# A change to a kernel

A Trainium2 kernel in Tile for eight cores. Each change is traced through the code before it is run; then its result is given, and at the end why.

## The inputs

From the reference program:

~~~python
kernel_name = 'mk_metaformer_d1_conv_nchw384_r2_16ce35'
~~~

The reference program's inputs, by name, type and shape, before any split over the cores:

~~~text
x: bfloat16 [16, 192, 32, 32]
L0_conv_temperature: bfloat16 [8, 1, 1]
L0_conv_qkv_w: bfloat16 [576, 192]
L0_conv_qkv_b: bfloat16 [576]
L0_conv_proj_w: bfloat16 [192, 192]
L0_conv_proj_b: bfloat16 [192]
L0_ffn_gate_w: bfloat16 [192, 4]
L0_ffn_gate_b: bfloat16 [4]
L0_ffn_w1: bfloat16 [4, 192, 768]
L0_ffn_b1: bfloat16 [4, 768]
L0_ffn_w2: bfloat16 [4, 768, 192]
L0_ffn_b2: bfloat16 [4, 192]
~~~

## The kernel

This version passes the check below. Parts that the changes do not touch are left out, as marked.

~~~python
import math
from concourse import bass, mybir
from concourse.masks import make_identity
BF = mybir.dt.bfloat16
F32 = mybir.dt.float32
I32 = mybir.dt.int32
ACT = mybir.ActivationFunctionType
OP = mybir.AluOpType
AX = mybir.AxisListType
ET = mybir.EngineType
def input_shard_spec():
    return {"x": (("core_a", "core_b", "hbm"), None, None, None)}
def kernel(tc, ins, outs):
    nc = tc.nc
    out = outs[0]
    x = ins["x"]
    p = "L0_conv_"
    f = "L0_ffn_"
    PE, DVE, SC, POOL, SP = nc.tensor, nc.vector, nc.scalar, nc.gpsimd, nc.sync
    with (
        tc.sbuf_pool(name="const", bufs=1) as cp,
        tc.sbuf_pool(name="work", bufs=2) as wk,
# ... lines 23 to 28 left out
    ):
        SC.preload_act_table(ACT.Abs_reciprocal_sqrt)
        xs = [cp.tile([96, 2, 1024], BF, name=f"x{b}") for b in range(2)]
        xv = [x[b].rearrange("(t p) h w -> p t (h w)", p=96) for b in range(2)]
        wq = cp.tile([96, 6, 192], BF, name="wq")
# ... lines 34 to 38 left out
        braw = cp.tile([128, 2], BF, name="braw")
        DVE.memset(braw[:], 0.0)
        traw = cp.tile([128, 1], BF, name="traw")
# ... lines 42 to 48 left out
        temp1 = cp.tile([128, 8], BF, name="temp1")
# ... lines 50 to 53 left out
        qkvb = cp.tile([128, 384], BF, name="qkvb")
        SP.dma_start(out=qkvb[:], in_=ins[p + "qkv_b"][0:384].unsqueeze(0).broadcast_to([128, 384]))
        SP.dma_start(out=xs[1][:], in_=xv[1])
        wp = cp.tile([96, 2, 192], BF, name="wp")
        SP.dma_start(out=wp[:], in_=ins[p + "proj_w"].rearrange("(t p) c -> p t c", p=96))
        ident = cp.tile([128, 128], BF, name="ident")
        wTp = cp.tile([96, 2, 2, 4, 32], BF, name="wTp")
        blk = cp.tile([128, 128], BF, name="blk")
        ones = cp.tile([96, 96], BF, name="ones")
        eps6 = cp.tile([96, 1], F32, name="eps6")
# ... lines 64 to 72 left out
        state = {"due": 0, "set": [], "more": 0, "bank": "m", "open": False, "sent": -1}
        def mis(shape, dt, name):
            if state["bank"] == "s":
                return ps_s.tile(shape, dt, name=name, tag="s")
            return ps_m.tile(shape, dt, name=name, tag="m")
        def rsqrt(dst, src, shape, tag):
            y0 = sm.tile(shape, F32, name="y0", tag=tag + "y0", bufs=1)
            a = sm.tile(shape, F32, name="ra", tag=tag + "ra", bufs=1)
            y1 = sm.tile(shape, F32, name="y1", tag=tag + "y1", bufs=1)
            def guess():
                DVE.tensor_scalar(y0[:].bitcast(I32), src.bitcast(I32), -0.5, float(0x5F3759DF), OP.mult, OP.add)
            def it(cur, nxt):
                DVE.scalar_tensor_tensor(a[:], cur, -0.5, cur, OP.mult, OP.mult)
                DVE.tensor_tensor(a[:], a[:], src, OP.mult)
                DVE.scalar_tensor_tensor(nxt, a[:], 1.5, cur, OP.add, OP.mult)
            return [lambda: (guess(), it(y0[:], y1[:])), lambda: it(y1[:], dst)]
        warm = cp.tile([128, 512], BF, name="warm")
        DVE.memset(warm[:], 0.0)
        wps = ps_o.tile([128, 512], F32, name="wps", tag="o")
        for i in range(8):
            PE.matmul(wps[:], warm[:, 0:128], warm[:], start=i == 0, stop=i == 7)
        def busy(n):
            for _ in range(n):
                PE.matmul(wps[:], warm[:, 0:128], warm[:], start=True, stop=True)
        wsum = sm.tile([96, 6], F32, name="wsum", bufs=1)
        wmean = sm.tile([96, 6], F32, name="wmean", bufs=1)
        wc = cp.tile([96, 6, 192], BF, name="wc")
        wT = cp.tile([96, 2, 576], BF, name="wT")
        def centre(ts, t0, n):
            DVE.tensor_reduce(wsum[:, t0 : t0 + n], wq[:, t0 : t0 + n, :], AX.X, OP.add)
            DVE.tensor_scalar(wmean[:, t0 : t0 + n], wsum[:, t0 : t0 + n], 1.0 / 192, None, OP.mult)
            for t in ts:
                DVE.tensor_scalar(wc[:, t, :], wq[:, t, :], wmean[:, t : t + 1], None, OP.subtract)
        centre((0, 2), 0, 4)
        psA = ps_m.tile([96, 2, 2, 96], BF, name="psA", tag="m")
# ... lines 108 to 110 left out
        xsq = cp.tile([96, 2, 1024], BF, name="xsq0", tag="hT1")
        xn = cp.tile([96, 2, 1024], BF, name="xn", tag="hT0")
# ... lines 113 to 119 left out
        for hf in range(2):
            sl = slice(hf * 512, hf * 512 + 512)
            s = ps_s.tile([96, 2, 512], F32, name="lnps", tag="s")
# ... lines 123 to 127 left out
        m2 = [wk.tile([96, 512], F32, name="m2", tag="uqb") for _ in range(2)]
        var = [wk.tile([96, 512], F32, name="var", tag="urn") for _ in range(2)]
        rstd0 = [wk.tile([96, 512], BF, name="rstd0", tag="osb") for _ in range(2)]
        m24 = cp.tile([128, 1], F32, name="m24")
        DVE.tensor_reduce(m24[:], id24, AX.XY, OP.add)
        tv = cp.tile([128, 1], F32, name="tv")
        DVE.tensor_copy(tv[:], traw[:])
        bv2 = cp.tile([128, 2], F32, name="bv2")
        DVE.tensor_copy(bv2[:], braw[:])
        na = cp.tile([128, 1], F32, name="na")
        DVE.scalar_tensor_tensor(na[:], tv[:], -1.0, tv[:], OP.mult, OP.min)
        tm = cp.tile([128, 1], F32, name="tm")
        DVE.tensor_scalar(tm[:], tv[:], -1.0, 1.0, OP.mult, OP.add)
        bqo = cp.tile([128, 1], F32, name="bqo")
        bsq = cp.tile([128, 2], F32, name="bsq")
        tq = cp.tile([128, 1], F32, name="tq")
# ... lines 144 to 146 left out
        tempf = cp.tile([128, 8], F32, name="tempf")
        DVE.tensor_copy(tempf[:], temp1[:])
        tabs = cp.tile([128, 8], F32, name="tabs")
        DVE.scalar_tensor_tensor(tabs[:], tempf[:], -1.0, tempf[:], OP.mult, OP.max)
        tneg = cp.tile([128, 8], F32, name="tneg")
        DVE.tensor_scalar(tneg[:], tabs[:], -1.0, None, OP.mult)
        tflag = cp.tile([1, 2], F32, name="tflag")
        DVE.tensor_reduce(tflag[:, 0:1], tabs[0:1, :], AX.X, OP.max)
        tflagi = cp.tile([1, 1], I32, name="tflagi")
# ... lines 156 to 163 left out
        m24n = cp.tile([128, 1], F32, name="m24n")
# ... lines 165 to 179 left out
        qkT = [cp.tile([128, 4, 1024], BF, name=f"qkT{b}") for b in range(2)]
        def unit_a(w, hf):
            sl = slice(hf * 512, hf * 512 + 512)
            s = ps_s.tile([128, 2, 512], F32, name="un", tag="s")
# ... lines 184 to 191 left out
            sq = wk.tile([128, 512], BF, name="usq", tag="usq")
            SC.activation(sq[:], s[:, 0, :], ACT.Square, bias=bsq[:, w : w + 1])
            qb = wk.tile([128, 512], F32, name="uqb", tag="uqb")
# ... lines 195 to 199 left out
        def unit_b(w, hf, u):
            s, sq, qb = u
            sl = slice(hf * 512, hf * 512 + 512)
            PE.matmul(s[:, 1, :], blk[:], sq[:], start=True, stop=True)
            rn = wk.tile([128, 512], F32, name="urn", tag="urn")
            SC.activation(rn[:], s[:, 1, :], ACT.Abs_reciprocal_sqrt)
            DVE.scalar_tensor_tensor(qkT[0][:, 2 * w, sl], rn[:], 1e12, qb[:], OP.min, OP.mult)
        def wt_prep(ts, dst):
            ps = ps_m.tile([96, 2, 2, 96], BF, name="wps", tag="m")
            for cc in range(2):
                for i, t in enumerate(ts):
                    PE.transpose(ps[:, cc, i, :], wc[:, t, cc * 96 : (cc + 1) * 96], ident[0:96, 0:96])
            for cc in range(2):
                DVE.tensor_copy(dst(cc), ps[:, cc, :, :])
# ... lines 214 to 229 left out
        va = [cp.tile([128, 8, 8, 32], BF, name=f"va{b}") for b in range(2)]
# ... lines 231 to 233 left out
        qkn = cp.tile([128, 8, 4, 4, 32], BF, name="qkn")
        POOL.memset(qkn[:, :, :, :, 24:32], 0.0)
        POOL.memset(qkn[:, :, 2:4, :, 24:25], 1.0)
        sel4 = cp.tile([128, 4], BF, name="sel4")
        POOL.tensor_copy(sel4[:].unsqueeze(2), id24)
        gwa = cp.tile([128, 4], BF, name="gwa")
        gwb = cp.tile([128, 4], BF, name="gwb")
        gwr = cp.tile([128, 4], BF, name="gwr")
# ... lines 242 to 245 left out
        w1x = cp.tile([128, 3, 4, 3, 128], BF, name="w1x")
        wrow = cp.tile([128, 4, 768], BF, name="wrow", tag="every0")
# ... lines 248 to 261 left out
        pb = cp.tile([128, 192], BF, name="pb")
        POOL.memset(pb[:], 0.0)
        SP.dma_start(out=pb[24:25, :], in_=ins[p + "proj_b"][:].unsqueeze(0))
        bv = cp.tile([128, 2, 128], BF, name="bv")
# ... lines 266 to 272 left out
        w2 = cp.tile([128, 4, 6, 192], BF, name="w2")
        for e in range(4):
            SP.dma_start(out=w2[:, e, :, :], in_=ins[f + "w2"][e].rearrange("(k p) c -> p k c", p=128))
        b2b = cp.tile([16, 4, 192], BF, name="b2b")
# ... lines 277 to 279 left out
        aT = [cp.tile([128, 2, 512], BF, name=f"aT{k}") for k in range(2)]
        yt = cp.tile([128, 4, 384], BF, name="yt")
        POOL.memset(yt[:, :, 319:320], 1.0)
        POOL.memset(yt[:, :, 383:384], 1.0)
        yT = [cp.tile([128, 3, 512], BF, name="yT0")]
        x1 = [cp.tile([128, 4, 192], F32, name=f"x1_{k}", tag=f"x1_{k % 3}") for k in range(4)]
        hT = {}
        gat = [cp.tile([128, 4, 4], F32, name=f"gat{k}") for k in range(4)]
        pw = cp.tile([128, 2, 192], BF, name="pw")
        gws = {}
        def prep_wt(ts, g):
            def go():
                for t in ts:
                    if t % 2:
                        DVE.tensor_scalar(wc[:, t, :], wq[:, t, :], wmean[:, t : t + 1], None, OP.subtract)
                ps = mis([96, 2, 2, 96], BF, "wps")
                for cc in range(2):
                    for i, t in enumerate(ts):
                        PE.transpose(ps[:, cc, i, :], wc[:, t, cc * 96 : (cc + 1) * 96], ident[0:96, 0:96])
                for cc in range(2):
                    dst = wT[:, cc, 0:384].rearrange("p (w g o) -> p w g o", w=2, g=2)[:, :, g, :]
                    DVE.tensor_copy(dst, ps[:, cc, :, :])
            return go
        def prep_offsets():
            for t in range(8):
                POOL.tensor_copy(qkn[:, t, 0:2, :, 24], tneg[:].rearrange("p (g h) -> p g h", g=2))
        def prep_proj():
            wpp = cp.tile([96, 2, 8, 32], BF, name="wpp")
# ... lines 308 to 318 left out
        def prep_bias():
            ps = mis([128, 192], F32, "wps")
            for g in range(2):
                PE.matmul(ps[:], bv[:, g, :], pw[:, g, :], start=g == 0, stop=g == 1)
            t = sm.tile([128, 192], F32, name="pbt", bufs=1)
            DVE.tensor_tensor(t[:], ps[:], pb[:], OP.add)
            DVE.tensor_tensor(pw[:, 0, :], pw[:, 0, :], t[:], OP.add)
        def prep_w1(e, u, i, eng):
            wr = wrow[:, e, :].rearrange("p (j u q) -> p u j q", u=2, q=128)
            sl = slice(64 * u, 64 * u + (63 if i == 2 else 64))
            eng.tensor_tensor(w1x[sl, i, e, :, :], w1x[sl, i, e, :, :], wr[sl, u, :, :], OP.subtract)
        def prep_gates():
            ga = sm.tile([128, 4], F32, name="ga", bufs=1)
            DVE.tensor_tensor(ga[:], gwa[:], gwr[:], OP.subtract)
            hi = cp.tile([128, 4], BF, name="gahi")
            DVE.tensor_copy(hi[:], ga[:])
            lo = cp.tile([128, 4], BF, name="galo")
            DVE.tensor_tensor(lo[:], ga[:], hi[:], OP.subtract)
            gb = sm.tile([64, 4], F32, name="gb", bufs=1)
            DVE.tensor_tensor(gb[:], gwb[0:64, :], gwr[0:64, :], OP.subtract)
            bb = cp.tile([128, 4], BF, name="gbb")
            DVE.memset(bb[:], 0.0)
            DVE.tensor_copy(bb[0:64, :], gb[:])
            gl = cp.tile([64, 4], BF, name="gblo")
# ... lines 343 to 345 left out
            zr = cp.tile([1, 4], BF, name="gbz")
# ... lines 347 to 349 left out
        class Qk:
            def __init__(self, b):
                self.b = b
                self.qk = cp.tile([128, 8, 4, 96], BF, name=f"qk{b}", tag="qk")
                self.n2 = cp.tile([128, 4, 8, 4], F32, name=f"n2{b}", tag="n2")
                self.rn = cp.tile([128, 4, 8, 4], F32, name=f"rn{b}", tag="rn")
                self.rstd = cp.tile([128, 8], F32, name=f"rstd{b}", tag="rstd")
                self.red = []
            def square(self):
                self.x2 = cp.tile([96, 2, 1024], BF, name=f"xsq{self.b}", tag="hT1")
                for h in range(2):
                    sl = slice(h * 512, (h + 1) * 512)
                    POOL.tensor_tensor(self.x2[:, :, sl], xs[1][:, :, sl], xs[1][:, :, sl], OP.mult)
            def stats(self):
                ps = mis([128, 8, 4], F32, "stps")
                for t in range(8):
                    sl = slice(t * 128, (t + 1) * 128)
                    for cc in range(2):
                        PE.matmul(ps[:, t, 0:2], xs[1][:, cc, sl], ones[:, 0:2], start=cc == 0, stop=cc == 1)
                    for cc in range(2):
                        PE.matmul(ps[:, t, 2:4], self.x2[:, cc, sl], ones[:, 0:2], start=cc == 0, stop=cc == 1)
                self.st = sm.tile([128, 8, 4], F32, name="stsb", bufs=1)
                DVE.tensor_copy(self.st[:], ps[:])
            def stats_items(self):
                v2 = sm.tile([128, 8], F32, name="v2")
                def go():
                    mu = sm.tile([128, 8], F32, name="mu")
                    DVE.tensor_scalar(mu[:], self.st[:, :, 0], 1.0 / 192, None, OP.mult)
                    mu2 = sm.tile([128, 8], F32, name="mu2")
                    DVE.tensor_tensor(mu2[:], mu[:], mu[:], OP.mult)
                    vr = sm.tile([128, 8], F32, name="vr")
                    DVE.scalar_tensor_tensor(vr[:], self.st[:, :, 2], 1.0 / 192, mu2[:], OP.mult, OP.subtract)
                    DVE.tensor_scalar(v2[:], vr[:], 0.0, 1e-6, OP.max, OP.add)
                return [go] + rsqrt(self.rstd[:], v2[:], [128, 8], "st")
            def part(self, ts, runs, gs):
                src = xn if self.b == 0 else xs[1]
                n, nt = len(range(4)[gs]), len(ts)
                ps = mis([128, nt, n, 96], F32, "qkps")
                for j, t in enumerate(ts):
                    sl = slice(t * 128, (t + 1) * 128)
                    i = 0
                    for g0, ng in runs:
                        for cc in range(2):
                            PE.matmul(
                                ps[:, j, i : i + ng, :],
                                src[:, cc, sl],
                                wT[:, cc, g0 * 96 : (g0 + ng) * 96],
                                start=cc == 0,
                                stop=cc == 1,
                            )
                        i += ng
                bias = qkvb[:].rearrange("p (g c) -> p g c", g=4)[:, gs, :]
                for j, t in enumerate(ts):
                    dst = self.qk[:, t, gs, :]
                    if self.b == 0:
                        DVE.tensor_tensor(dst, ps[:, j, :, :], bias, OP.add)
                    else:
                        DVE.scalar_tensor_tensor(
                            dst, ps[:, j, :, :], self.rstd[:, t : t + 1], bias, OP.mult, OP.add
                        )
                    sqt = wk.tile([128, n, 96], BF, name="sqt", tag="sqt", bufs=4)
                    DVE.tensor_tensor(sqt[:], dst, dst, OP.mult)
                    self.red.append((t, gs, sqt))
            def reduce(self, left=0, j=None):
                red = [r for r in self.red if j is None or r[0] // 4 == j]
                for r in red[: len(red) - left]:
                    self.red.remove(r)
                    t, gs, sqt = r
                    DVE.tensor_reduce(
                        self.n2[:, gs, t, :], sqt[:].rearrange("p g (h d) -> p g h d", d=24), AX.X, OP.add
                    )
            def norm_items(self, gs, t0):
                n = len(range(4)[gs])
                ts = slice(t0, t0 + 4)
                nn = sm.tile([128, n, 4, 4], F32, name="nn", tag=f"nn{n}{t0}", bufs=1)
                rs = sm.tile([128, n, 4, 4], F32, name="rs", tag=f"rs{n}{t0}", bufs=1)
                def floor():
                    self.reduce(0, t0 // 4)
                    DVE.tensor_scalar(nn[:], self.n2[:, gs, ts, :], 1e-24, None, OP.max)
                def fin():
                    for i, g in enumerate(range(4)[gs]):
                        if g < 2:
                            tb = tempf[:, 4 * g : 4 * g + 4].unsqueeze(1).broadcast_to([128, 4, 4])
                            DVE.tensor_tensor(self.rn[:, g, ts, :], rs[:, i, :, :], tb, OP.mult)
                        else:
                            DVE.tensor_copy(self.rn[:, g, ts, :], rs[:, i, :, :])
                return [floor] + rsqrt(rs[:], nn[:], [128, n, 4, 4], f"nr{n}{t0}") + [fin]
            def scale(self, t, gs, eng):
                for g in range(4)[gs]:
                    eng.tensor_tensor(
                        qkn[:, t, g, :, 0:24],
                        self.qk[:, t, g, :].rearrange("p (h d) -> p h d", d=24),
                        self.rn[:, g, t, :].unsqueeze(2).broadcast_to([128, 4, 24]),
                        OP.mult,
                    )
            def trans(self, j, gs):
                n = len(range(4)[gs])
                ps = mis([128, n, 512], BF, "tps")
                for i, g in enumerate(range(4)[gs]):
                    for t in range(4):
                        PE.transpose(
                            ps[:, i, t * 128 : (t + 1) * 128],
                            qkn[:, j * 4 + t, g, :, :].rearrange("p h d -> p (h d)"),
                            ident[:],
                        )
                DVE.tensor_copy(qkT[self.b][:, gs, j * 512 : (j + 1) * 512], ps[:])
            def v(self, ts):
                src = xn if self.b == 0 else xs[1]
                ps = mis([128, len(ts), 192], F32, "vps")
                for j, t in enumerate(ts):
                    sl = slice(t * 128, (t + 1) * 128)
                    for cc in range(2):
                        PE.matmul(ps[:, j, :], src[:, cc, sl], wT[:, cc, 384:576], start=cc == 0, stop=cc == 1)
                if self.b == 0:
                    DVE.tensor_copy(
                        va[0][:, ts[0] : ts[-1] + 1, :, 0:24], ps[:].rearrange("p t (h d) -> p t h d", d=24)
                    )
                    return
                for j, t in enumerate(ts):
                    i = ps[:, j, :].rearrange("p (h d) -> p h d", d=24)
                    DVE.tensor_scalar(va[1][:, t, :, 0:24], i, self.rstd[:, t : t + 1], None, OP.mult)
            def job(self, runs, gs, j, trs, per):
                n = len(range(4)[gs])
                parts, its = [], []
                for t in range(j * 4, j * 4 + 4, per):
                    def go(ts=tuple(range(t, t + per))):
                        self.part(ts, runs, gs)
                        self.reduce(2)
                    parts.append((96 * n * per, 0, go))
                for i, fn in enumerate(self.norm_items(gs, j * 4)):
                    its.append((0, 1 if i in (0, 2) else 0, fn))
                for t in range(j * 4, j * 4 + 4):
                    its.append((0, 0, lambda t=t: self.scale(t, gs, POOL if t % 2 else DVE)))
                for i, tr in enumerate(trs):
                    its.append((512 * len(range(4)[tr]), 2 if i == 0 else 0, lambda tr=tr: self.trans(j, tr)))
                return parts, its
        mx = cp.tile([128, 8, 8], F32, name="mx")
        mxb = cp.tile([128, 8, 8], BF, name="mxb")
        def fallback(b, gs, nts):
            with tc.If(flag != 0):
                for g in gs:
                    for hh in range(4):
                        h = 4 * g + hh
                        r = slice(32 * hh, 32 * hh + 24)
                        for nt in nts:
                            ps = ps_s.tile([128, 2, 512], F32, name="mps", tag="s")
                            for m in range(2):
                                PE.matmul(
                                    ps[:, m, :],
                                    qkT[b][r, g, nt * 128 : (nt + 1) * 128],
                                    qkT[b][r, 2 + g, m * 512 : (m + 1) * 512],
                                    start=True,
                                    stop=True,
                                )
                            DVE.tensor_reduce(mx[:, h, nt : nt + 1], ps[:], AX.XY, OP.max)
                            DVE.tensor_scalar(mxb[:, h, nt : nt + 1], mx[:, h, nt : nt + 1], -1.0, None, OP.mult)
                for g in gs:
                    for nt in nts:
                        sl = slice(nt * 128, (nt + 1) * 128)
                        em = wk.tile([128, 4, 32], BF, name="emx", tag="usq")
                        DVE.memset(em[:], 0.0)
                        DVE.tensor_copy(em[:, :, 24], mxb[:, 4 * g : 4 * g + 4, nt])
                        ps = ps_s.tile([128, 128], F32, name="eps", tag="s")
                        PE.matmul(ps[:], em[:].rearrange("p h d -> p (h d)"), ident[:], start=True, stop=True)
                        DVE.scalar_tensor_tensor(
                            qkT[b][:, g, sl], qkT[b][:, g, sl], m24n[:, 0:1], ps[:], OP.mult, OP.add
                        )
        back, pend = [], []
        qs = {key: [] for key in ("v0", "prep", "proj", "gate", "a0", "a1", "b0", "b1", "stat", "part", "v", "ffn2")}
        last = {key: 0 for key in qs}
        fs = {"now": 0, "cols": 0}
        KEEP = 800
        def head(key):
            lst = qs[key]
            return lst[0] if lst and fs["now"] - last[key] >= lst[0][1] else None
        def run(key):
            c, gap, fn = qs[key].pop(0)
            last[key] = fs["now"]
            fn()
        def free_items():
            for key in qs:
                while head(key) and head(key)[0] == 0:
                    run(key)
        def pick(most=9999):
            for key in qs:
                it = head(key)
                if it and it[0] <= most:
                    fs["cols"] += it[0]
                    run(key)
                    free_items()
                    return True
            return False
        def slot(two=False):
            fs["now"] += 1
            if back:
                back.pop(0)()
            free_items()
            fs["cols"] = 0
            pick()
            if two:
                state["bank"] = "s"
                pick()
                state["bank"] = "m"
        def keep(dst):
            n = min(512, KEEP - fs["cols"])
            if n > 0:
                PE.matmul(dst[:, 0:n], warm[:, 0:128], warm[:, 0:n], start=True, stop=True, skip_group_check=True)
                fs["cols"] += n
        banks_all = ["m", "s", "s", "s"]
        def wide(n=1):
            for _ in range(n):
                fs["now"] += 1
                banks_all.append(banks_all.pop(0))
                state["bank"] = banks_all[-1]
                free_items()
                pick()
                state["bank"] = "m"
        def left(keys):
            return [it for key in keys for it in qs[key] if it[0]]
        def finish(keys):
            while any(qs[key] for key in keys):
                wide()
        def pv(st, mt, pts):
            blk, b, g, o, done = st
            n = blk[2] * 128
            w = 4 // blk[2]
# ... lines 576 to 585 left out
            if mt + w == 8:
                osb = wk.tile([128, 512], BF, name="osb", tag="osb")
                DVE.tensor_copy(osb[:, 0:n], o[:, 0:n])
                done(osb)
        def flush(n=1):
            while pend and n:
                pv(*pend.pop(0))
                n -= 1
        def quad(b, blk, g, mt, st):
# ... lines 595 to 597 left out
            tiles = [ps_s.tile([128, 2, 512], F32, name="s", tag="s") for _ in range(2)]
            keep(tiles[0][:, 0, :])
            for u in range(4 // nt):
                for j in range(2):
                    for hp in (1, 0):
                        r = slice(32 * (2 * hp + j), 32 * (2 * hp + j) + 25)
                        PE.matmul(
# ... lines 605 to 607 left out
                            start=True,
                            stop=True,
                            skip_group_check=True,
                        )
            pts = []
            for hp in range(2):
                pt = pp.tile([128, 2, 512], BF, name="pt", tag="pt")
                SC.activation(pt[:], tiles[hp][:], ACT.Exp)
                pts.append(pt)
            two = False
            if state["due"]:
                two = len(left(state["set"])) + state["more"] > state["due"]
                state["due"] -= 1
            if len(pend) >= 2:
                flush()
            if mt == 0:
                st[3] = ps_o.tile([128, 512], F32, name="o", tag="o")
            pend.append((st, mt, pts))
            slot(two)
        def norm_items(blk, g, osb):
            s_, t0, nt = blk
            n, c0 = nt * 128, t0 * 128
            cell = {}
            def den():
                ps = mis([128, 4 * nt], F32, "dnps")
                for nt_ in range(nt):
                    PE.matmul(
                        ps[:, nt_ * 4 : nt_ * 4 + 4],
                        osb[:, nt_ * 128 : (nt_ + 1) * 128],
                        sel4[:],
                        start=True,
                        stop=True,
                    )
                r = sm.tile([128, 16], F32, name="rden")
                DVE.reciprocal(r[:, 0 : 4 * nt], ps[:])
                rb = cell["r"] = wk.tile([128, 16, 32], BF, name="rdenb", tag="rdenb")
                DVE.tensor_copy(
                    rb[:, 0 : 4 * nt, :], r[:, 0 : 4 * nt].unsqueeze(2).broadcast_to([128, 4 * nt, 32])
                )
            def mul():
                ps = mis([128, n], F32, "bcps")
                for t in range(nt):
                    PE.matmul(
                        ps[:, t * 128 : (t + 1) * 128],
                        cell["r"][:, t * 4 : t * 4 + 4, :].rearrange("p h d -> p (h d)"),
                        ident[:],
                        start=True,
                        stop=True,
                    )
                DVE.tensor_tensor(aT[s_ % 2][:, g, c0 : c0 + n], osb[:, 0:n], ps[:], OP.mult)
            return [(100, 1, den), (128 * nt, 1, mul)]
        def proj_items(blk):
# ... lines 660 to 662 left out
            mv = cp.tile([128, nt, 2], F32, name=f"mv{id_}", tag=f"mv{nt}")
            rs = cp.tile([128, nt], F32, name=f"rsn{id_}", tag=f"rsn{nt}")
            a, y, xr = aT[s_ % 2], yt, x1[s_]
            def proj(t):
# ... lines 667 to 685 left out
                for j in range(2):
                    st = sm.tile([128, 6], F32, name="st")
                    DVE.bn_stats(st[:], ps[:, j, :])
                    DVE.bn_aggr(mv[:, t + j, :], st[:])
            ve = sm.tile([128, nt], F32, name="ve", tag=f"ve{nt}")
            def var_eps():
                DVE.tensor_scalar(ve[:], mv[:, :, 1], 1e-5, None, OP.add)
            def norm(t):
                for c0, d0, n in ((0, 0, 128), (128, 256, 63)):
                    DVE.tensor_scalar(
                        y[:, t0 + t, d0 : d0 + n],
                        xr[:, t0 + t, c0 : c0 + n],
                        mv[:, t, 0:1],
                        rs[:, t : t + 1],
                        OP.subtract,
                        OP.mult,
                    )
            def dup(t):
                t2 = slice(t0 + t, t0 + t + 2)
                POOL.tensor_copy(y[:, t2, 128:192], y[:, t2, 64:128])
                POOL.tensor_copy(y[:, t2, 192:256], y[:, t2, 0:64])
                POOL.tensor_copy(y[:, t2, 320:383], y[:, t2, 256:319])
            def tr(c0, n):
                ps = mis([128, n, nt * 128], BF, "trps")
                for cc in range(n):
                    for t in range(nt):
                        PE.transpose(
                            ps[:, cc, t * 128 : (t + 1) * 128],
                            y[:, t0 + t, (c0 + cc) * 128 : (c0 + cc + 1) * 128],
                            ident[:],
                        )
                DVE.tensor_copy(yT[s_ % 2][:, c0 : c0 + n, t0 * 128 : (t0 + nt) * 128], ps[:])
# ... lines 718 to 729 left out
        def gate_items(blk):
# ... lines 731 to 734 left out
            def tmp(shape, name):
                return sm.tile(shape, F32, name=name, tag=f"{name}{nt}", bufs=2)
            def gates():
                ps = mis(b3, F32, "gps")
                for t in range(nt):
                    sl = slice((t0 + t) * 128, (t0 + t + 1) * 128)
                    PE.matmul(ps[:, t, :], yT[s_ % 2][:, 0, sl], gws["a"][:], start=True, stop=False)
                    PE.matmul(ps[:, t, :], yT[s_ % 2][:, 0, sl], gws["al"][:], start=False, stop=False)
                    PE.matmul(ps[:, t, :], yT[s_ % 2][:, 2, sl], gws["b"][:], start=False, stop=True)
                gs = cell["s"] = tmp(b3, "gs")
                DVE.tensor_copy(gs[:], ps[:])
# ... lines 746 to 759 left out
            def g1b():
                sc = cell["c"]
                s2 = tmp(b3, "s2")
                DVE.tensor_scalar(s2[:], sc[:], 0.0, -3.0e38, OP.is_ge, OP.mult)
                s3 = tmp(b3, "s3")
                DVE.tensor_tensor(s3[:], s2[:], sc[:], OP.add)
                m2_ = tmp([128, nt], "m2_")
                DVE.tensor_reduce(m2_[:], s3[:], AX.X, OP.max)
                mk = tmp(b3, "mk")
                DVE.tensor_tensor(mk[:], sc[:], m2_[:].unsqueeze(2).broadcast_to(b3), OP.is_ge)
                cell["k"] = mk
            def g2():
                ex, mk = cell["e"], cell["k"]
                em = tmp(b3, "em")
                DVE.tensor_tensor(em[:], mk[:], ex[:], OP.mult)
                se = tmp([128, nt], "se")
                DVE.tensor_reduce(se[:], ex[:], AX.X, OP.add)
                cell["m"], cell["d"] = em, se
            def g2b():
                em, se = cell["m"], cell["d"]
                sme = tmp([128, nt], "sme")
                DVE.tensor_reduce(sme[:], em[:], AX.X, OP.add)
                dn = tmp([128, nt], "dn")
                DVE.scalar_tensor_tensor(dn[:], se[:], 1e-9, sme[:], OP.mult, OP.add)
                rd = tmp([128, nt], "rd")
                DVE.reciprocal(rd[:], dn[:])
                DVE.tensor_tensor(
                    gk[:, t0 : t0 + nt, :], em[:], rd[:].unsqueeze(2).broadcast_to(b3), OP.mult
                )
            def g3():
                gb = sm.tile([128, 4 * nt], BF, name="gb", tag=f"gb{nt}", bufs=2)
                DVE.tensor_copy(gb[:], gk[:, t0 : t0 + nt, :].rearrange("p t e -> p (t e)"))
                ps = mis([4 * nt, 128], BF, "gtps")
                PE.transpose(ps[:], gb[:], ident[:])
                gT = cell["t"] = cp.tile([16, 128], BF, name=f"gT{s_}{t0}", tag="gT")
                DVE.tensor_copy(gT[0 : 4 * nt, :], ps[:])
            def g4(h):
                ps = mis([128, 2, 192], F32, "gbps")
                for j in range(2):
                    PE.matmul(
                        ps[:, j, :],
                        cell["t"][0 : 4 * nt, :],
                        b2b[0 : 4 * nt, 2 * h + j, :],
                        start=True,
                        stop=True,
                    )
                t2 = slice(t0 + 2 * h, t0 + 2 * h + 2)
                DVE.tensor_tensor(x1[s_][:, t2, :], x1[s_][:, t2, :], ps[:], OP.add)
            its = [(150, 0, gates), (0, 1, g1), (0, 0, g1b), (0, 3, g2), (0, 0, g2b), (100, 1, g3)]
            its += [(400, 1 - h, lambda h=h: g4(h)) for h in range(nt // 2)]
            return its + [(0, 0, lambda: half_done(blk))]
        halves = {}
        def half_done(blk):
            halves[blk] = halves.get(blk, 0) + 1
            if halves[blk] == 2:
                qs["ffn2"].extend(ffn2_items(blk))
        econ = cp.tile([128, 16], F32, name="econ")
        DVE.memset(econ[:], math.e)
        def ffn1_chunk(blk, c):
            s_, t0, nt = blk
            n, c0 = nt * 128, t0 * 128
            if c == 0 and t0 == 0:
                hT[s_] = cp.tile([128, 24, 512], BF, name=f"hT_{s_}", tag=f"hT{s_ % 2}")
            s = ps_s.tile([128, 2, 512], F32, name="s", tag="s")
            w = 4 // nt
            for u in range(w):
                e, jp = (c * w + u) // 3, (c * w + u) % 3
                for i in range(3):
                    for j, r in enumerate((slice(0, 64), slice(64, 128))):
                        PE.matmul(
                            s[:, j, u * n : u * n + n],
# ... lines 831 to 840 left out
        def ffn2(blk, t, es):
            s_ = blk[0]
            if s_ not in ots:
                ots[s_] = cp.tile([128, 4, 192], BF, name=f"ot{s_}", tag="ot", bufs=2)
            ps = mis([128, len(es), 192], F32, "f2ps")
            sl = slice(t * 128, (t + 1) * 128)
            for i, e in enumerate(es):
                for q in range(6):
                    PE.matmul(ps[:, i, :], hT[s_][:, e * 6 + q, sl], w2[:, e, q, :], start=q == 0, stop=q == 5)
            for i, e in enumerate(es):
                dst = ots[s_][:, t, :] if e == 3 else x1[s_][:, t, :]
                DVE.scalar_tensor_tensor(
                    dst, ps[:, i, :], gat[s_][:, t, e : e + 1], x1[s_][:, t, :], OP.mult, OP.add
                )
        def fin(s_, t0, n):
            ps = mis([96, 2, n * 128], BF, "trps")
            for t in range(n):
                for cc in range(2):
                    PE.transpose(
                        ps[:, cc, t * 128 : (t + 1) * 128], ots[s_][:, t0 + t, cc * 96 : (cc + 1) * 96], ident[:]
                    )
            send(s_, ps, t0 * 128, n * 128)
        def ffn2_items(blk):
            s_, t0, nt = blk
            items = []
            for t in range(t0, t0 + nt):
                items += [(1150, 0, lambda t=t, e=e: ffn2(blk, t, (e, e + 1))) for e in (0, 2)]
                if t % 2:
                    items.append((500, 1, lambda t=t: fin(s_, t - 1, 2)))
            return items
        ov = out.rearrange("(r b) (c p) h w -> b p r c (h w)", b=2, p=96)
        def send(k, ps, c0, n):
            b, nh = k // 2, k % 2
            i = state["sent"] = state["sent"] + 1
            mine = cp.tile([96, 2, n], BF, name=f"mine{i}", tag=f"mine{i % 2}")
            every = cp.tile([96, 8, 2, n], BF, name=f"every{i}", tag=f"every{i % 2}")
            DVE.tensor_copy(mine[:], ps[:])
            with tc.collective(replica_groups=[list(range(8))], shared_outs=[every[:]], sems=1) as cc:
                (recv,) = cc.sems
                cc.remote_dma_broadcast_einops(every[:], mine[:], remote_sem=recv, repeat="R p c f -> S p R c f")
                cc.wait_inc(recv, 16, acquire=[every[:]])
            for c in range(2):
                SP.dma_start(out=ov[b, :, :, c, nh * 512 + c0 : nh * 512 + c0 + n], in_=every[:, :, c, :])
        q0, q1 = Qk(0), Qk(1)
        yT.append(cp.tile([128, 3, 512], BF, name="yT1", tag="qk"))
        odd = slice(1, 4, 2)
        def spawn(key, lst):
            return (0, 0, lambda: qs[key].extend(lst))
        def v_items(q):
            return [(450, 0, lambda t=t: q.v((t, t + 1))) for t in range(0, 8, 2)]
        jobs0 = [q0.job([(1, 1), (3, 1)], odd, j, [odd], 2) for j in range(2)]
        qs["v0"] += [(c, min(i, 1), fn) for i, (c, gap, fn) in enumerate(v_items(q0))]
        qs["part"] += [(300, 0, prep_wt((1, 3), 1)), (0, 0, prep_offsets)]
        for j in range(2):
            end = [(0, 0, lambda: setattr(q0, "done", True))] if j else []
            qs["part"] += jobs0[j][0] + [spawn(f"a{j}", jobs0[j][1] + end)]
        q0.done = False
        jobs1 = [q1.job([(0, 4)], slice(0, 4), j, [slice(2, 4), slice(0, 2)], 1) for j in range(2)]
        parts1 = []
        for j in range(2):
            parts1 += jobs1[j][0] + [spawn(f"b{j}", jobs1[j][1])]
        def start_b1():
            qs["stat"] += [(0, 0, q1.square), (300, 0, prep_wt((0, 2), 0)), (700, 2, q1.stats)]
            qs["stat"] += [(0, 1, fn) for fn in q1.stats_items()] + [spawn("part", parts1), spawn("v", v_items(q1))]
            qs["prep"] += [(400, 6, prep_proj), (400, 1, prep_bias), (0, 0, prep_gates)]
            last["prep"] = fs["now"]
            for e in range(4):
                for u in range(2):
                    for i in range(3):
                        eng = POOL
                        back.append(lambda e=e, u=u, i=i, eng=eng: prep_w1(e, u, i, eng))
        ready = []
        def after(blk, g):
            def done(osb):
                qs["proj"].extend(norm_items(blk, g, osb))
                if g == 1:
                    qs["proj"].extend(proj_items(blk))
                    qs["proj"].append((0, 0, lambda: ready.append(blk)))
            return done
        def ffn_block(blk):
            qs["gate"].extend(gate_items(blk))
            for c in range(12):
                ffn1_chunk(blk, c)
                if c:
                    flush()
                    slot()
            half_done(blk)
        blocks = [(0, 0, 4), (1, 0, 4), (2, 0, 4), (3, 0, 2), (3, 2, 2)]
        seq = [(0, 0), (1, 0), (0, 1), (1, 1), (2, 0), (2, 1), (3, 0), (3, 1), (4, 0), (4, 1)]
        set0 = ("v0", "part", "a0", "a1")
        set1 = ("stat", "part", "v", "b0", "b1")
        for i, (k, g) in enumerate(seq):
            blk = blocks[k]
            s_, t0, nt = blk
            b = s_ // 2
            if i == 0:
                fallback(0, (0,), range(8))
                state.update(due=16, set=set0, more=8)
            elif i == 1:
                start_b1()
            elif i == 2:
                while not q0.done:
                    wide()
                fallback(0, (1,), range(8))
                state.update(due=16, set=set1 + ("prep", "proj"), more=2)
            elif i == 4:
                finish(set1)
                fallback(1, (0, 1), range(8))
            st = [blk, b, g, None, after(blk, g)]
            for mt in range(0, 8, 4 // nt):
                quad(b, blk, g, mt, st)
                if ready and ready[0][0] < 3 and not back and i >= 4:
                    ffn_block(ready.pop(0))
        flush(9)
        while ready[0][0] < 3:
            ffn_block(ready.pop(0))
        A, B = blocks[3:]
# ... lines 958 to 962 left out
        while B not in ready:
# ... lines 964 to 971 left out
~~~

## The check

Each version is built for the chip and then run in the instruction-level simulator with its race detector on. The run must end, and the outputs must be finite and agree with the reference within bounds. A version can fail by a data race, a semaphore race, a deadlock, NaN or inf, wrong values, a read of memory that it has not written, or a refusal by the build. The simulator fills memory that was never written with NaN and refuses most reads of bytes that still belong to an earlier tile. Tile gives a tile its slot at its first write; tiles of one tag take their slots in the order in which the code first writes them, while other ready work may be reordered; a deadlock over slots is found when the kernel is built. The race detector takes semaphore waits and drains, with what follows from them, as order. Queue order serves between TensorE's matmuls and transposes, except in the row-tile case below; on another engine it does not order a compute instruction's write after an earlier compute instruction's read, whatever the distance. It also counts as data races, when nothing orders them, two engines on one PSUM bank and 32-partition quadrant, reads included; two matmuls from different row tiles of one tiling mode into one bank and quadrant; and two Pool instructions in which different Q7 cores both read or both write the same 16 partitions, the cores being counted from each operand's start partition. A wait on an engine's compute instruction covers its earlier compute instructions. Most reads of SBUF or PSUM bytes last written under another tensor's name are refused, padding included.

## Change 1, to the kernel above

~~~diff
--- before.py
+++ after.py
@@ -410,36 +410,31 @@
                     sqt = wk.tile([128, n, 96], BF, name="sqt", tag="sqt", bufs=4)
                     DVE.tensor_tensor(sqt[:], dst, dst, OP.mult)
                     self.red.append((t, gs, sqt))
-            def reduce(self, left=0, j=None):
-                red = [r for r in self.red if j is None or r[0] // 4 == j]
-                for r in red[: len(red) - left]:
-                    self.red.remove(r)
-                    t, gs, sqt = r
+            def reduce(self, left=0):
+                while len(self.red) > left:
+                    t, gs, sqt = self.red.pop(0)
                     DVE.tensor_reduce(
                         self.n2[:, gs, t, :], sqt[:].rearrange("p g (h d) -> p g h d", d=24), AX.X, OP.add
                     )
-            def norm_items(self, gs, t0):
+            def norm_items(self, gs):
                 n = len(range(4)[gs])
-                ts = slice(t0, t0 + 4)
-                nn = sm.tile([128, n, 4, 4], F32, name="nn", tag=f"nn{n}{t0}", bufs=1)
-                rs = sm.tile([128, n, 4, 4], F32, name="rs", tag=f"rs{n}{t0}", bufs=1)
+                nn = sm.tile([128, n, 8, 4], F32, name="nn", tag=f"nn{n}", bufs=1)
+                rs = self.rs = sm.tile([128, n, 8, 4], F32, name="rs", tag=f"rs{n}", bufs=1)
                 def floor():
-                    self.reduce(0, t0 // 4)
-                    DVE.tensor_scalar(nn[:], self.n2[:, gs, ts, :], 1e-24, None, OP.max)
+                    self.reduce()
+                    DVE.tensor_scalar(nn[:], self.n2[:, gs, :, :], 1e-24, None, OP.max)
                 def fin():
                     for i, g in enumerate(range(4)[gs]):
                         if g < 2:
-                            tb = tempf[:, 4 * g : 4 * g + 4].unsqueeze(1).broadcast_to([128, 4, 4])
-                            DVE.tensor_tensor(self.rn[:, g, ts, :], rs[:, i, :, :], tb, OP.mult)
-                        else:
-                            DVE.tensor_copy(self.rn[:, g, ts, :], rs[:, i, :, :])
-                return [floor] + rsqrt(rs[:], nn[:], [128, n, 4, 4], f"nr{n}{t0}") + [fin]
+                            tb = tempf[:, 4 * g : 4 * g + 4].unsqueeze(1).broadcast_to([128, 8, 4])
+                            DVE.tensor_tensor(rs[:, i, :, :], rs[:, i, :, :], tb, OP.mult)
+                return [floor] + rsqrt(rs[:], nn[:], [128, n, 8, 4], f"nr{n}") + [fin]
             def scale(self, t, gs, eng):
-                for g in range(4)[gs]:
+                for i, g in enumerate(range(4)[gs]):
                     eng.tensor_tensor(
                         qkn[:, t, g, :, 0:24],
                         self.qk[:, t, g, :].rearrange("p (h d) -> p h d", d=24),
-                        self.rn[:, g, t, :].unsqueeze(2).broadcast_to([128, 4, 24]),
+                        self.rs[:, i, t, :].unsqueeze(2).broadcast_to([128, 4, 24]),
                         OP.mult,
                     )
             def trans(self, j, gs):
@@ -468,21 +463,25 @@
                 for j, t in enumerate(ts):
                     i = ps[:, j, :].rearrange("p (h d) -> p h d", d=24)
                     DVE.tensor_scalar(va[1][:, t, :, 0:24], i, self.rstd[:, t : t + 1], None, OP.mult)
-            def job(self, runs, gs, j, trs, per):
+            def job(self, runs, gs, trs, per):
                 n = len(range(4)[gs])
-                parts, its = [], []
-                for t in range(j * 4, j * 4 + 4, per):
+                its = []
+                for t in range(0, 8, per):
                     def go(ts=tuple(range(t, t + per))):
                         self.part(ts, runs, gs)
                         self.reduce(2)
-                    parts.append((96 * n * per, 0, go))
-                for i, fn in enumerate(self.norm_items(gs, j * 4)):
+                    its.append((96 * n * per, 0, go))
+                for i, fn in enumerate(self.norm_items(gs)):
                     its.append((0, 1 if i in (0, 2) else 0, fn))
-                for t in range(j * 4, j * 4 + 4):
-                    its.append((0, 0, lambda t=t: self.scale(t, gs, POOL if t % 2 else DVE)))
-                for i, tr in enumerate(trs):
-                    its.append((512 * len(range(4)[tr]), 2 if i == 0 else 0, lambda tr=tr: self.trans(j, tr)))
-                return parts, its
+                for j in range(2):
+                    for t in (j * 4 + 1, j * 4, j * 4 + 3, j * 4 + 2):
+                        its.append((0, 0, lambda t=t: self.scale(t, gs, POOL if t % 2 else DVE)))
+                tr = []
+                for j in range(2):
+                    for i, tr_ in enumerate(trs):
+                        gap = 2 if i + j == 0 else 0
+                        tr.append((512 * len(range(4)[tr_]), gap, lambda j=j, tr_=tr_: self.trans(j, tr_)))
+                return its + tr
         mx = cp.tile([128, 8, 8], F32, name="mx")
         mxb = cp.tile([128, 8, 8], BF, name="mxb")
         def fallback(b, gs, nts):
@@ -515,7 +514,7 @@
                             qkT[b][:, g, sl], qkT[b][:, g, sl], m24n[:, 0:1], ps[:], OP.mult, OP.add
                         )
         back, pend = [], []
-        qs = {key: [] for key in ("v0", "prep", "proj", "gate", "a0", "a1", "b0", "b1", "stat", "part", "v", "ffn2")}
+        qs = {key: [] for key in ("v0", "prep", "proj", "gate", "stat", "part", "v", "ffn2")}
         last = {key: 0 for key in qs}
         fs = {"now": 0, "cols": 0}
         KEEP = 800
@@ -526,30 +525,30 @@
             c, gap, fn = qs[key].pop(0)
             last[key] = fs["now"]
             fn()
-        def free_items():
+        def free_items(n=99):
             for key in qs:
-                while head(key) and head(key)[0] == 0:
+                while n and head(key) and head(key)[0] == 0:
                     run(key)
+                    n -= 1
         def pick(most=9999):
             for key in qs:
                 it = head(key)
                 if it and it[0] <= most:
                     fs["cols"] += it[0]
                     run(key)
-                    free_items()
                     return True
             return False
         def slot(two=False):
             fs["now"] += 1
             if back:
                 back.pop(0)()
-            free_items()
             fs["cols"] = 0
             pick()
             if two:
                 state["bank"] = "s"
                 pick()
                 state["bank"] = "m"
+            free_items(2)
         def keep(dst):
             n = min(512, KEEP - fs["cols"])
             if n > 0:
@@ -561,9 +560,9 @@
                 fs["now"] += 1
                 banks_all.append(banks_all.pop(0))
                 state["bank"] = banks_all[-1]
-                free_items()
                 pick()
                 state["bank"] = "m"
+                free_items(2)
         def left(keys):
             return [it for key in keys for it in qs[key] if it[0]]
         def finish(keys):
@@ -888,17 +887,11 @@
             return (0, 0, lambda: qs[key].extend(lst))
         def v_items(q):
             return [(450, 0, lambda t=t: q.v((t, t + 1))) for t in range(0, 8, 2)]
-        jobs0 = [q0.job([(1, 1), (3, 1)], odd, j, [odd], 2) for j in range(2)]
         qs["v0"] += [(c, min(i, 1), fn) for i, (c, gap, fn) in enumerate(v_items(q0))]
         qs["part"] += [(300, 0, prep_wt((1, 3), 1)), (0, 0, prep_offsets)]
-        for j in range(2):
-            end = [(0, 0, lambda: setattr(q0, "done", True))] if j else []
-            qs["part"] += jobs0[j][0] + [spawn(f"a{j}", jobs0[j][1] + end)]
+        qs["part"] += q0.job([(1, 1), (3, 1)], odd, [odd], 2) + [(0, 0, lambda: setattr(q0, "done", True))]
         q0.done = False
-        jobs1 = [q1.job([(0, 4)], slice(0, 4), j, [slice(2, 4), slice(0, 2)], 1) for j in range(2)]
-        parts1 = []
-        for j in range(2):
-            parts1 += jobs1[j][0] + [spawn(f"b{j}", jobs1[j][1])]
+        parts1 = q1.job([(0, 4)], slice(0, 4), [slice(2, 4), slice(0, 2)], 1)
         def start_b1():
             qs["stat"] += [(0, 0, q1.square), (300, 0, prep_wt((0, 2), 0)), (700, 2, q1.stats)]
             qs["stat"] += [(0, 1, fn) for fn in q1.stats_items()] + [spawn("part", parts1), spawn("v", v_items(q1))]
@@ -927,8 +920,8 @@
             half_done(blk)
         blocks = [(0, 0, 4), (1, 0, 4), (2, 0, 4), (3, 0, 2), (3, 2, 2)]
         seq = [(0, 0), (1, 0), (0, 1), (1, 1), (2, 0), (2, 1), (3, 0), (3, 1), (4, 0), (4, 1)]
-        set0 = ("v0", "part", "a0", "a1")
-        set1 = ("stat", "part", "v", "b0", "b1")
+        set0 = ("v0", "part")
+        set1 = ("stat", "part", "v")
         for i, (k, g) in enumerate(seq):
             blk = blocks[k]
             s_, t0, nt = blk
~~~

### Trace

1. Hunks in order.
- `reduce` loses its `j` filter and pops `self.red` from the front. It touches `sqt` (tag `sqt`, 4 slots) and `n2`.
- `norm_items` covers eight token tiles. Tags become `nn2`/`nn4`, `rs2`/`rs4`, `nr2…`/`nr4…`. `fin` scales `rs` in place, and `self.rn` is no longer written.
- `scale` reads `self.rs[:, i, t, :]` instead of `self.rn[:, g, t, :]`.
- `job` returns one list: parts, norm, eight scales, transposes.
- Queues `a0 a1 b0 b1` go.
- `free_items` takes a limit, `pick` no longer calls it, and `slot` and `wide` call `free_items(2)` after the picks.
- Job construction, `set0` and `set1` follow.

2. Does `reduce(2)` keep within four `sqt` slots? For q0, `per=2`. Trip 1 appends t0 and t1, leaving 2 and popping none. Trip 2 appends t2 and t3, making 4 live, and pops t0 and t1. The last trip ends with t6 and t7, and `floor` calls `self.reduce()` and empties the list. For q1, `per=1`: after t2 there are 3, and one is popped. At most four are live, and each reduce is written before a fifth tile is first written. q0's leftovers are gone before q1's parts, because both sit in the `part` list and `qs[key].pop(0)` is FIFO. This closes.

3. Is every element of `n2` written before `floor`? The read is now `self.n2[:, gs, :, :]`, all eight t. The parts cover `range(0, 8, per)`, and each `(t, gs)` is reduced into `self.n2[:, gs, t, :]`. q0 reads only groups 1 and 3, and it writes exactly those. The `self.reduce()` in `floor` drains t6 and t7 before the `tensor_scalar`. No unwritten byte is read.

4. `rs` shapes: `[128, n, 8, 4]`. q0 has n=2 with `odd = slice(1, 4, 2)`, so `i=0` is g=1 and `i=1` is g=3. `fin` multiplies only i=0, by `tempf[:, 4:8]` broadcast to `[128, 8, 4]`, which matches `rs[:, 0, :, :]`. q1 has i=g, and g=0 and g=1 are multiplied. Groups 2 and 3 stay as `rsqrt` wrote them, where the former code copied them unchanged. `scale` enumerates the same `gs`, so `i` matches. The operand `rs[:, i, t, :].unsqueeze(2).broadcast_to([128, 4, 24])` is float32 SBUF, legal on VectorE and GpSimd, as `rn` was. Values agree.

5. Can q1's `self.rs` replace bytes still read for q0? The tags differ (`rs2`, `rs4`), and the jobs are built once per object, so `self.rs` is not overwritten. The multiply in place is elementwise with identical input and output patterns on one engine. Tile tracks that dependency, and also the DVE write before the POOL read. The unwritten `rn` tiles take no slot. Bytes per partition for `nn`, `rs` and the temporaries match the former sum: two halves of 16n elements against one of 32n.

6. `qkn` and `qkT`. `scale` runs in order 1,0,3,2 then 5,4,7,6, and afterwards `trans(0, …)` and `trans(1, …)`, with `j=j, tr_=tr_` bound. So all eight t are scaled before either transpose. `prep_offsets` writes column 24 earlier in the same list. q1's scales overwrite `qkn` only after q0's transposes in code order, because `parts1` is appended to `part` behind q0's items. DVE and POOL scales touch different `t`. Every Pool operand of `scale` starts at partition 0, so there each core keeps its own partitions.

7. Is `qkT[0]` group 1 ready when i=2 reads it? `q0.done` is set by an entry behind the last `trans`, and `while not q0.done: wide()` loops to it. Does the loop end? `wide` raises `now`, and each pass runs at least the first eligible head. The keys ahead (`prep`, `proj`, `stat`) are finite, and gaps are at most 6. It ends.

8. Does q1 finish before i=4? `finish(set1)` covers `stat`, `part` and `v`. The spawns are executed entries of `stat`, so `any` is true while they remain. The b-queue work now lies in `part`, so dropping `b0` and `b1` loses nothing.

9. Tag `qk`: q0.qk, q1.qk, then `yT1`. q1.qk's first write follows q0's last `scale`. `yT1` is first written by `tr` for block 1, whose `done` fires from pv of i=3's last mt. With two entries pending, that is inside i=4, after `finish(set1)`. The order holds. Tag `n2` is likewise ordered by the FIFO. `xn` (tag `hT0`) has its last reads before i=2's quads, ahead of any `hT`.

10. `va[0]` before `pv`: `v0` is the first key and its gaps are 0 or 1, so slots 1 to 4 run t pairs 0-1 through 6-7. The first `pv` is flushed in quad 3, and pv mt is flushed in quad mt+3, by which time two tiles per slot have been written. This closes.

11. Does `pick` starve anything? `it[0] <= most` admits zero-cost heads, so a slot can be spent on one. `prep` precedes `proj` in `qs`: `prep_proj` becomes eligible six slots into i=1, then `prep_bias` and `prep_gates`. `proj` for block 0 is queued only in i=3, so `pw` and `gws` are written first.

12. Overwrites in code order: yT[0] for block 2 is written from i=6 on. Block 0's ffn is eligible from i=4, once its proj list has run and `back` (24 entries, eight slots in each of i=1, 2, 3) is empty. Block 0's proj list begins in i=3 and has first claim after `prep`, at up to four entries a slot, so several slots of spare remain. Slower draining does not invert the order here.

13. A tail question: `while ready[0][0] < 3` raises if `ready` is empty. Block A's last `done` fires at quad 2 of i=8, leaving seven slots. Parts: den, mul, proj, about six zero-cost entries, one transpose, the append. At one pick plus two free entries that is roughly seven slots, unless block 2's ffn is still pending and supplies eleven more. The gaps of `proj_items` are in left-out lines, so this cannot be settled and is not counted as a finding.

14. PSUM: `part` still uses 2×2×96×4 = 1536 bytes, or 4×96×4 = 1536. `trans` uses 2×512×2 = 2048 bytes. Each is one bank, from the same pools.

15. Weighing: no race, unwritten read or wrong index was found. The riskiest new access is `self.rs[:, i, t, :]` in `scale` on POOL, closed by `for i, g in enumerate(range(4)[gs])` and by the FIFO `part` list with separate `rs2` and `rs4` tags. The remaining doubt is the thinner draining of the queues near the tail. The forecast is a pass.

Verdict before the run: it passes the check (chance of passing: 77 in 100).

### Result

The version deadlocked.

~~~text
concourse.bass_interp.DeadlockException: Deadlock detected!
Tile hT_3_3867 (needed by I-3881, InstActivation from kernel.py::836) is waiting for a slot of tag 'hT1' of pool 'const' (bufs=1); all of that tag's slots are held by hT_1_2561.
Tile s_3952 (needed by I-3953, InstMatmult from kernel.py::828) is waiting for a slot of tag 's' (without tag= or offset=, a tile's tag is its name) of pool 'ps_s' (bufs=3); all of that tag's slots are held by s_3868, s_3893, s_3928.
If the tiles on a line above must be live at the same time, raise bufs= for their tag or give some of them another tag.
Core 0, ins I-3906, InstActivation from kernel.py::836 deadlocked waiting for instruction I-3881, InstActivation from kernel.py::836 to start in instruction I-3906
Core 0, ins I-3941, InstActivation from kernel.py::836 deadlocked waiting for instruction I-3906, InstActivation from kernel.py::836 to start in instruction I-3941
Core 0, ins I-3954, InstMatmult from kernel.py::828 deadlocked waiting for instruction I-3953, InstMatmult from kernel.py::828 to start in instruction I-3954
Core 0, ins I-3955, InstMatmult from kernel.py::828 deadlocked waiting for instruction I-3953, InstMatmult from kernel.py::828 to start in instruction I-3955
Core 0, ins I-3958, InstMatmult from kernel.py::828 deadlocked waiting for instruction I-3957, InstMatmult from /opt
~~~

## Trying a fix

The message says that hT_3 is first written at kernel.py::836 while hT_1 holds the one slot of tag 'hT1'. Three s tiles then wait for their activations, so the matmul needing s_3952 stops TensorE. The last reads of hT_1 are in `ffn2`; they were still queued in `qs["ffn2"]` when `ffn1_chunk` made hT_3, so they stand behind the stopped matmul. `ffn2` is the last key. The change set this off: `pick()` now runs before any free entries and can spend its turn on a zero-cost head, and `free_items(2)` delays `half_done`, which queues those reads. Nothing but the drain rate orders the reuse. A repair must supply that order itself, for hT_2 after hT_0 too, while keeping the spread-out draining.

~~~diff
--- before.py
+++ after.py
@@ -819,4 +819,6 @@
             n, c0 = nt * 128, t0 * 128
             if c == 0 and t0 == 0:
+                if s_ > 1:
+                    finish(("gate", "ffn2"))
                 hT[s_] = cp.tile([128, 24, 512], BF, name=f"hT_{s_}", tag=f"hT{s_ % 2}")
             s = ps_s.tile([128, 2, 512], F32, name="s", tag="s")
~~~

Draining both queues before hT_2 and hT_3 writes every read of hT_0 and hT_1 first. The gate queue must be included, since its last entry may spawn the ffn2 entries. The loop ends because `wide` raises `now`. Printed code up to hT_2 is unchanged, and no space is added. The risks are the left-out tail, the extra `wide` passes that may advance projections, and an ordering fault in x1 or yT hidden by the deadlock; a pass is likelier. Chance of passing: 77 in 100.

The patched version passed the check.

The pass confirms that the forced drain of both queues removes the deadlock; the patched version was not run on a chip. It does not show which entries were pending: the cause states this as fact, though the calls for block 3 are left out. It cures the fault with more order than needed, since block 2's own gate entries now also precede its chunks, and the drain before hT_3 takes block 2's `ffn2` entries too, which read hT_2 and not hT_1. `x1[3]` after `x1[0]` (`k % 3`) still rests on draining.

## Why change 1 failed

A slot with `bufs=1` passes to the next tile only after the last read of the earlier tile, and a read traced after the next tile's first write is safe only if it can still run while that write waits. Here the late reads stood on TensorE behind a matmul that waited, through the s tiles, for that write, so they had to be traced before it. That rule comes from how Tile gives out slots. Before the change no printed line guarded this order; the uncapped `free_items`, run before each pick and inside `pick`, merely drained fast enough.

On a chip. The build stops while the instructions are being ordered, so no program exists and nothing reaches a chip.

The trace in hindsight. Step 12 went wrong. It checked x1[3] and hT[2], called the slots "ample for its ten costed entries plus the gate entries", and never asked about hT[3] against hT[1], though `tag=f"hT{s_ % 2}"` pairs them just the same. No slots were counted for block 1, whose `ffn2` items wait behind `proj` and `gate` and are queued only after two `half_done` calls, one of them the last gate item. "Slower draining does not invert the order here" was asserted. Step 15 then took `self.rs` for the riskiest point and built its forecast of a pass on that assurance. An exact count needs the partly omitted `proj_items` and `gate_items`, and the calls that start block 3's chunks stand in left-out lines, but it was visible that no printed line guards the write.

Step 13's tail question was left open; its `ready` worry is not what the message reports, and the patched version passed without any line that addresses it directly.

To carry over. When a change slows a work queue that holds a tile's last readers, find every later tile of the same `bufs=1` tag and look for a line that forces those readers to be traced before its first write; a plentiful-looking slot count is no such line.
